# A change to a kernel

A Trainium2 kernel in raw Bass. Each change is traced through the code before it is run; then its result is given, and at the end why.

## The inputs

From the reference program:

~~~python
kernel_name = 'mk_conv_preact_d2_conv_nchw64_r2_238195'
~~~

The reference program's inputs, by name, type and shape:

~~~text
x: float32 [4, 32, 128, 128]
L0_conv_W_in: float32 [255, 32]
L0_conv_W_dw: float32 [85, 1, 3, 3]
L0_conv_fft_weight: float32 [85, 1, 1, 8, 5]
L0_conv_W_out: float32 [32, 85]
L1_conv_W_in: float32 [255, 32]
L1_conv_W_dw: float32 [85, 1, 3, 3]
L1_conv_fft_weight: float32 [85, 1, 1, 8, 5]
L1_conv_W_out: float32 [32, 85]
~~~

## The kernel

This version passes the check below. Parts that the changes do not touch are left out, as marked.

~~~python
from contextlib import ExitStack
import numpy as np
import concourse.bass as bass
import concourse.mybir as mybir
F32 = mybir.dt.float32
F16 = mybir.dt.float16
I32 = mybir.dt.int32
ALU = mybir.AluOpType
ACT = mybir.ActivationFunctionType
AX = mybir.AxisListType
LAYERS = 2
B, C, H, W = 4, 32, 128, 128
HID = 85
P = 8
Q = 4
BW = W // Q
TH, TW = 16, 8
PIX = TH * TW
STRIPS = BW // TW
TPS = H // TH
TPI = STRIPS * TPS
# ... lines 22 to 24 left out
SC = (H + 2) * TW
SW = H * TW
IW = H * BW
GC = Q * HID
# ... lines 29 to 32 left out
SS = XS * WS
EPS = 1e-5
# ... lines 35 to 41 stand in the diff
GROUPS = [((HI, 0, HI), (HI, 1, HI)),
          ((HI, 0, LO), (HI, 1, LO)),
          ((LO, 0, HI), (LO, 1, HI)),
          ((HI, -1, HI), (HI, -1, LO))]
PASSES = [(A, -1), (A, 0), (A, 1), (BB, -1), (BB, 0), (BB, 1), (T, -1)]
NPASS = len(PASSES)
ORDER = (0, 1, -1)
PROJECTIONS = 3
TAPS = 11
PLACED = PROJECTIONS + TAPS
# ... lines 52 to 63 stand in the diff
            return ctx.enter_context(nc.sbuf_tensor(name, shape, dt))
# ... lines 65 to 79 stand in the diff
        wdw = [r[:, 3 * HID:] for r in raw]
        fft = [sb(f"fft{i}", [KH, HID]) for i in range(LAYERS)]
        vh = sb("vh", [128, 9, HID], F16)
        vl = sb("vl", [128, 9, HID], F16)
        wh = sb("wh", [128, 3 * HID], F16)
        wl = sb("wl", [128, 3 * HID], F16)
        amax = sb("amax", [128, LAYERS, 3])
        top = sb("top", [3, LAYERS])
        spread = sb("spread", [3, LAYERS, 3])
# ... lines 89 to 92 left out
        cw = [sb(f"cw{i}", [128, NPASS, HID], F16) for i in range(LAYERS)]
        pw = [sb(f"pw{i}", [128, 2, HID], F16) for i in range(LAYERS)]
        weff = [sb(f"weff{i}", [128, HID]) for i in range(LAYERS)]
        wo = [sb(f"wo{i}", [HID, C]) for i in range(LAYERS)]
        gsc = [sb(f"gsc{i}", [128, 1]) for i in range(LAYERS)]
        osc = [sb(f"osc{i}", [128, 1]) for i in range(LAYERS)]
        st = [sb(f"st{i}", [128, 2 * STRIPS, 6]) for i in range(LAYERS)]
        gathered = sb("gathered", [128, Q, 2 * STRIPS * 6])
        inside = sb("inside", [128, 2])
        mv = sb("mv", [128, len(STATS), 2])
# ... lines 103 to 105 left out
        rstd = sb("rstd", [128, len(STATS)])
        rstd_edge = sb("rstd_edge", [128, len(STATS), 2])
# ... lines 108 to 110 left out
        g = sb("g", [128, 2, GC])
        y32 = sb("y32", [128, 2, GC])
# ... lines 113 to 119 stand in the diff
        ps_u = [bank("ps_u0"), bank("ps_u1")]
        ps_g, ps_z, ps_ft, ps_o = (bank(n) for n in ("ps_g", "ps_z", "ps_ft", "ps_o"))
        s_id = sem("s_id")
        s_basis = sem("s_basis")
        s_fold_in = sem("s_fold_in")
# ... lines 125 to 130 stand in the diff
        s_amax = sem("s_amax")
        s_turned = sem("s_turned")
        s_spread = sem("s_spread")
        s_top = sem("s_top")
# ... lines 135 to 141 stand in the diff
        s_wl = sem("s_wl")
        s_vh = sem("s_vh")
        s_vl = sem("s_vl")
        s_table = sem("s_table")
        s_st = sem("s_st")
        s_sent = sem("s_sent")
        s_gathered = sem("s_gathered")
        s_mv = sem("s_mv")
# ... lines 150 to 155 left out
        s_norm = sem("s_norm")
        s_cleared = sem("s_cleared")
        s_out_edge = sem("s_out_edge")
        s_edge = sem("s_edge")
        s_xn = sem("s_xn")
# ... lines 161 to 167 stand in the diff
        s_z = sem("s_z")
        s_y = sem("s_y")
# ... lines 170 to 176 left out
        s_ft = sem("s_ft")
        s_o = sem("s_o")
        s_res = sem("s_res")
        s_out = [sem(f"s_out{i}") for i in range(2)]
        block = ctx.enter_context(nc.Block())
        def need(eng, semaphore, value):
            if value > 0:
                eng.wait_ge(semaphore, value)
        def steps():
            return range(-LEAD, TILES + DRAIN)
        def live(i, offset):
            return 0 <= i + offset < TILES
        def layer(tile):
            return tile // LT
        def place(strip):
            return strip // (B * STRIPS), strip // STRIPS % B, strip % STRIPS
        def staged(i, parts_of_a_strip):
            if i < 0:
                at = 2 * (i + LEAD)
                return 1, [p for p in parts_of_a_strip.values() if at <= p < at + 2 or i == -1 and p > at]
# ... lines 197 to 232 stand in the diff
            def load_image(b):
                sp.dma_start(x[:, b, :, :].rearrange("p r w -> p (r w)"),
                             x_in[:, b * IW:(b + 1) * IW]).then_inc(s_x[b], 16)
            for k in range(STRIPS):
                rows = H // STRIPS
                sp.dma_start(x[:, 0, rows * k:rows * k + rows, :].rearrange("p r w -> p (r w)"),
                             x_in[:, rows * BW * k:rows * BW * (k + 1)]).then_inc(s_x0[k], 16)
            sp.dma_start(edge[0][:, 0, :, :], edges_in[:, 0, :, :]).then_inc(s_edge_in[0], 16)
            sp.dma_start(bas[:, :, :], basis).then_inc(s_basis, 16)
            sp.dma_start(inv[:, :, :], inverse).then_inc(s_basis, 16)
            for l in range(LAYERS):
                sp.dma_start(wo[l][:, :], w_out[l]).then_inc(s_wo, 16)
# ... lines 245 to 256 stand in the diff
            for strip in (ALL - 2, ALL - 1):
                store(sp, strip)
            for parity in s_out:
                sp.wait_ge(parity, 16 * B * STRIPS // 2)
        @block.tensor
# ... lines 262 to 278 stand in the diff
                at = TW * (1 + TH * (i % TPS) + dy)
                return stack[(i // TPS) % 2][0:rows, kind, q, at:at + PIX]
            def conv(i, q):
                w = cw[layer(i)]
                for m, (kind, dy) in enumerate(PASSES):
                    rows = 3 * C if kind == T else 128
                    mm(ps_s[i % 2][:, HID * q:HID * (q + 1)], pixels(kind, i, q, dy, rows), w[0:rows, m, :],
                       start=(q == 0 and m == 0), stop=False)
            def project(bank, which, i, bands):
                for q in bands:
# ... lines 289 to 310 stand in the diff
                    need(pe, s_f, i - 1)
# ... lines 312 to 325 stand in the diff
                    need(pe, s_gelu, i)
# ... lines 327 to 336 stand in the diff
                    project(ps_u[(i + 3) % 2], 0, i + 3, range(Q)).then_inc(s_u, 1)
                if live(i, 0):
                    project(ps_g, 1, i, range(Q // 2, Q)).then_inc(s_gate, 1)
                    conv(i, 2)
                if live(i, 2):
# ... lines 342 to 347 left out
                    mm(ps_z[:, 0:GC], bas[:, 0, :], ul[:, k, :], start=False, stop=True).then_inc(s_z, 1)
                if live(i, 0):
# ... lines 350 to 352 left out
                    mm(s[:, 0:GC], inv[:, 0, :], yh[:, k, :], start=False, stop=False)
                    mm(s[:, 0:GC], inv[:, 1, :], yh[:, k, :], start=False, stop=False)
                    need(pe, s_yl, i + 1)
                    mm(s[:, 0:GC], inv[:, 0, :], yl[:, k, :], start=False, stop=True).then_inc(s_s, 1)
        @block.scalar
# ... lines 358 to 372 stand in the diff
                return slice(C * group, C * group + C)
            def projection(l, k):
                act.wait_ge(s_wh, l + 1)
# ... lines 376 to 391 stand in the diff
                elif n < PROJECTIONS + 8:
# ... lines 393 to 423 stand in the diff
                    need(act, s_u, i + 4)
                    need(act, s_z, i + 2)
                    nc.scalar.activation(uh[:, k, :], ps_u[k][:, 0:GC], ACT.Copy, scale=US).then_inc(s_uh, 1)
                if live(i, 0):
                    need(act, s_gate, i + 1)
                    need(act, s_f, i - 1)
                    nc.scalar.activation(g[:, i % 2, :], ps_g[:, 0:GC], ACT.Gelu,
                                         scale=gsc[layer(i)][:, 0:1]).then_inc(s_gelu, 1)
                if live(i, 2):
                    need(act, s_y, i + 3)
                    need(act, s_s, i + 1)
                    nc.scalar.activation(yh[:, i % 2, :], y32[:, i % 2, :], ACT.Copy).then_inc(s_yh, 1)
# ... lines 436 to 443 left out
                if 64 <= i < LT - 8 and i % TPS in (0, TPS - 1):
                    placing(1, 2 * (i // TPS - 8) + (i % TPS == TPS - 1))
        @block.gpsimd
        def _(pool):
            nc.gpsimd.memset(power[:, :], -0.5).then_inc(s_power, 1)
            pool.wait_ge(s_power, 1)
# ... lines 450 to 460 stand in the diff
            def root(e):
                pool.wait_ge(s_var, e + 1)
# ... lines 463 to 469 stand in the diff
                pool.wait_ge(s_out_edge, 2 * b + side + 1)
                if side:
                    dst, src = edge[1][C:128, b, 0, :], out_edge[0:128 - C, 1, :]
                else:
# ... lines 474 to 483 stand in the diff
                    need(pool, s_s, i + 1)
                    need(pool, s_yh, i + 3)
                    nc.gpsimd.tensor_tensor(yl[:, k, :], y32[:, k, :], yh[:, k, :], ALU.subtract).then_inc(s_yl, 1)
                for e, at in GATHER.items():
                    if i == at:
                        send(e)
                    if i == at + READ:
                        gather(e)
# ... lines 492 to 494 left out
                if 0 <= strip < B * STRIPS and strip % STRIPS in (0, STRIPS - 1):
                    b, side = strip // STRIPS, strip % STRIPS // (STRIPS - 1)
# ... lines 497 to 501 left out
        def _(dve):
            links = [0]
            v = nc.vector
            def link(ins):
                links[0] += 1
                ins.then_inc(s_chain, 1)
                dve.wait_ge(s_chain, links[0])
            def maxima(l):
                dve.wait_ge(s_w[l], 32)
                for k, (rows, w) in enumerate(((128, win[l]), (128, wdw[l]), (KH, fft[l][:, :]))):
                    last = v.tensor_reduce(amax[0:rows, l, k:k + 1], w, AX.X, ALU.max, apply_absolute_value=True)
                last.then_inc(s_amax, 1)
            def turned(l):
# ... lines 515 to 521 stand in the diff
                v.tensor_scalar(tops[:, l, 0:1], every[:, 0:1], 1e-30, None, ALU.max)
                link(v.tensor_reduce(tops[:, l, 1:2], every[:, 1:3], AX.X, ALU.max))
                link(v.tensor_scalar(tops[:, l, 1:2], tops[:, l, 1:2], 1e-30, None, ALU.max))
                link(v.tensor_scalar(p2[:, l, :].bitcast(I32), tops[:, l, :].bitcast(I32), 0x7F800000, None,
                                     ALU.bitwise_and))
                link(v.reciprocal(ip2[:, l, :], p2[:, l, :]))
                v.tensor_scalar(gsc[l][:, :], p2[:, l, 0:1], 1.0 / SS, None, ALU.mult)
                v.tensor_scalar(osc[l][:, :], p2[:, l, 0:1], p2[:, l, 1:2], 1.0 / SS, ALU.mult, ALU.mult)
            def scale(l):
                v.tensor_scalar(win[l], win[l], ip2[:, l, 0:1], WS, ALU.mult, ALU.mult).then_inc(s_scaled, 1)
            def merge(l):
                taps = wdw[l].rearrange("p (t o) -> p t o", t=9)
                dve.wait_ge(s_scaled, l + 1)
                v.scalar_tensor_tensor(taps, taps, ip2[:, l, 1:2],
                                       win[l][:, None, 0:HID].broadcast_to([128, 9, HID]),
# ... lines 537 to 575 stand in the diff
            def refine(e):
                dve.wait_ge(s_root, e + 1)
                v.tensor_scalar(nr[:, 1:2], nr[:, 0:1], nr[:, 0:1], ve[:, 0:1], ALU.mult, ALU.mult).then_inc(s_nr1, 1)
            def refine_more(e):
                dve.wait_ge(s_nr1, e + 1)
                v.tensor_scalar(nr[:, 2:3], nr[:, 1:2], -0.5, 1.5, ALU.mult, ALU.add).then_inc(s_nr2, 1)
            def inverse_root(e):
                dve.wait_ge(s_nr2, e + 1)
                v.tensor_scalar(rstd[:, e:e + 1], nr[:, 2:3], nr[:, 0:1], XS, ALU.mult, ALU.mult).then_inc(s_rstd, 1)
# ... lines 585 to 598 stand in the diff
                        dve.wait_ge(s_edge_in[min(b, 1)], 16)
# ... lines 600 to 614 stand in the diff
            for i in range(2):
                v.memset(parts[i][:, :, :, 0:TW], 0.0).then_inc(s_zero, 1)
                v.memset(parts[i][:, :, :, SC - TW:SC], 0.0).then_inc(s_zero, 1)
            for l in range(LAYERS):
# ... lines 619 to 646 stand in the diff
                    need(dve, s_s, i)
# ... lines 648 to 667 stand in the diff
                    if part == 0:
                        norm(strip)
                    else:
                        lo_part(strip, ORDER[part // 2 - 1])
                if live(i, 3):
# ... lines 673 to 675 left out
                    v.scalar_tensor_tensor(ul[:, k, :], ps_u[k][:, 0:GC], US, uh[:, k, :],
                                           ALU.mult, ALU.subtract).then_inc(s_ul, 1)
                if live(i, 2):
                    k = i % 2
                    need(dve, s_z, i + 3)
                    need(dve, s_yl, i + 1)
                    v.tensor_tensor(y32[:, k, :].rearrange("p (q o) -> p q o", q=Q),
# ... lines 683 to 695 stand in the diff
def fourier():
    yy, xx = np.meshgrid(np.arange(P), np.arange(P), indexing="ij")
    comps, sources, seen = [], [], set()
    for kh in range(P):
        for kw in range(P // 2 + 1):
# ... lines 701 to 705 left out
            src = [(kh, kw), mirror] if kw in (0, P // 2) else [(kh, kw)]
# ... lines 707 to 715 left out
def constants():
    basis, sources = fourier()
    full = np.zeros((PIX, PIX))
    for pix in range(PIX):
        r, c = divmod(pix, TW)
        full[pix, (r // P) * P * P:(r // P + 1) * P * P] = basis[(r % P) * P + c]
    full *= BS
    def split(m):
        hi = m.astype(np.float16)
        return hi, (m - hi.astype(np.float64)).astype(np.float16)
    fold = np.zeros((KH, 128), np.float32)
# ... lines 727 to 733 stand in the diff
    from concourse.bass_utils import run_bass_kernel_spmd
    x = np.asarray(inputs["x"]).reshape(B, C, H, Q, BW).transpose(3, 1, 0, 2, 4)
    edges = np.zeros((Q, C, B, 2, H), x.dtype)
    edges[1:, :, :, 0] = x[:-1, ..., -1]
    edges[:-1, :, :, 1] = x[1:, ..., 0]
    arrays = {"x": np.ascontiguousarray(x).reshape(Q * C, B * IW), "edges": edges.reshape(Q * C, B, 2, H)}
    for l in range(LAYERS):
        raw = {k: np.asarray(inputs[f"L{l}_conv_{k}"]) for k in ("W_in", "W_dw", "fft_weight", "W_out")}
        w_in = np.tile(raw["W_in"].T, (Q, 1))
        w_dw = np.broadcast_to(raw["W_dw"].reshape(HID, 9).T.reshape(9 * HID), (Q * C, 9 * HID))
        arrays[f"w_raw{l}"] = np.ascontiguousarray(np.concatenate([w_in, w_dw], 1))
        arrays[f"w_fft{l}"] = np.ascontiguousarray(raw["fft_weight"].reshape(HID, -1).T)
        arrays[f"w_out{l}"] = np.ascontiguousarray(raw["W_out"].T)
    arrays.update(constants())
    nc = bacc.Bacc("TRN2", target_bir_lowering=False, num_devices=1)
    ap = {k: nc.dram_tensor("in_" + k, a.shape, mybir.dt.from_np(a.dtype), kind="ExternalInput").ap()
          for k, a in arrays.items()}
# ... lines 751 to 757 stand in the diff
~~~

## The check

Each version is built for the chip and then run in the instruction-level simulator with its race detector on. The run must end, and the outputs must be finite and agree with the reference within bounds. A version can fail by a data race, a semaphore race, a deadlock, NaN or inf, wrong values, a read of memory that it has not written, or a refusal by the build. The simulator fills memory that was never written with NaN and refuses most reads of bytes that still belong to an earlier tile. The race detector takes semaphore waits and drains, with what follows from them, as order. Queue order serves between TensorE's matmuls and transposes, except in the row-tile case below; on another engine it does not order a compute instruction's write after an earlier compute instruction's read, whatever the distance. It also counts as data races, when nothing orders them, two engines on one PSUM bank and 32-partition quadrant, reads included; two matmuls from different row tiles of one tiling mode into one bank and quadrant; and two Pool instructions in which different Q7 cores both read or both write the same 16 partitions, the cores being counted from each operand's start partition. A wait on an engine's compute instruction covers its earlier compute instructions. Most reads of SBUF or PSUM bytes last written under another tensor's name are refused, padding included.

## Change 1, to the kernel above

~~~diff
--- before.py
+++ after.py
@@ -35,7 +35,8 @@
 HI, LO = 0, 1
 LEAD = 3
 DRAIN = 4
-WARM = 40
+WARM = 24
+OUT = 4
 KH = P * (P // 2 + 1)
 A, BB, T = range(3)
 KINDS = 3
@@ -52,12 +53,13 @@
 PAIRS_HI = [(k, q) for k in (0, 1, 3) for q in range(Q)]
 PAIRS_LO = [(2, q) for q in range(Q)]
 THIRDS = [(k, q) for q in range(Q) for k in range(3)]
-FIRST_LOADS = [(PAIRS_HI[i::3], PAIRS_LO[i::3], THIRDS[i::3]) for i in range(3)]
-STATS = [(0, 0), (0, 1), (0, 2), (1, 0), (0, 3), (1, 1), (1, 2), (1, 3)]
-GATHER = {2: 23, 3: 36, 4: 55, 5: 68, 6: 100, 7: 132}
-GATHER[1] = 0
-READ, AGGREGATE = 2, 5
-def build(nc, x_in, edges_in, w_raw, w_fft, w_out, basis, inverse, eye32, fold, sums, y_out):
+PIECES = ((0, 72), (72, H))
+FIRST_LOADS = [(PAIRS_HI[i::2], PAIRS_LO[i::2], THIRDS[i::2]) for i in range(2)]
+STATS = [(0, 0), (0, 1), (1, 0), (0, 2), (1, 1), (0, 3), (1, 2), (1, 3)]
+GATHER = {1: 8, 2: 36, 3: 40, 4: 68, 5: 72, 6: 100, 7: 132}
+READ, AGGREGATE = 1, 4
+SUMMING = {1: range(8), 2: (21, 23, 25, 29, 31, 33, 37, 39), 3: (53, 55, 57, 61, 63, 65, 69, 71)}
+def build(nc, x_in, edges_in, w_raw, w_fft, w_out, basis, inverse, squares, fold, sums, y_out):
     ctx = ExitStack()
     with ctx:
         def sb(name, shape, dt=F32):
@@ -65,15 +67,19 @@
         def sem(name):
             return ctx.enter_context(nc.semaphore(name))
         x = sb("x", [128, B, H, BW])
-        edge = [sb(f"edge{i}", [128, B, 2, H]) for i in range(LAYERS)]
+        edge1 = sb("edge1", [128, B, 2, H])
         out_edge = sb("out_edge", [128, 2, H])
         xn = sb("xn", [128, H, TW + 2])
         parts = [sb(f"parts{i}", [128, 2, 3, SC], F16) for i in range(2)]
         stack = [sb(f"stack{i}", [128, KINDS, Q, SC], F16) for i in range(2)]
         yo = [sb(f"yo{i}", [128, SW]) for i in range(2)]
+        edge = [yo[0][:, :].rearrange("p (b s h) -> p b s h", b=B, s=2), edge1]
         bas = sb("bas", [128, 2, 128], F16)
         inv = sb("inv", [128, 2, 128], F16)
-        id32 = sb("id32", [128, 128])
+        squares_sb = sb("squares_sb", [128, 2, 128])
+        id32, same = squares_sb[:, 0, :], squares_sb[:, 1, :]
+        own = sb("own", [128, Q])
+        apart = sb("apart", [128, Q, 2 * STRIPS * 6])
         fold_sb = sb("fold_sb", [KH, 128])
         raw = [sb(f"raw{i}", [128, 12 * HID]) for i in range(LAYERS)]
         win = [r[:, 0:3 * HID] for r in raw]
@@ -113,7 +119,7 @@
         yh = sb("yh", [128, 2, GC], F16)
         yl = sb("yl", [128, 2, GC], F16)
         f = sb("f", [128, 2, GC])
-        ft = sb("ft", [HID, 4, Q, 128])
+        ft = sb("ft", [HID, 2 * OUT, Q, 128])
         def bank(name):
             return ctx.enter_context(nc.psum_tensor(name, [128, 512], F32))
         ps_s = [bank("ps_s0"), bank("ps_s1")]
@@ -125,6 +131,8 @@
         s_w = [sem(f"s_w{i}") for i in range(LAYERS)]
         s_wo = sem("s_wo")
         s_x0 = [sem(f"s_x0_{i}") for i in range(STRIPS)]
+        s_apart = sem("s_apart")
+        s_joined = sem("s_joined")
         s_x = [sem(f"s_x{i}") for i in range(B)]
         s_edge_in = [sem(f"s_edge_in{i}") for i in range(2)]
         s_zero = sem("s_zero")
@@ -135,7 +143,8 @@
         s_fold = sem("s_fold")
         s_weff = sem("s_weff")
         s_chain = sem("s_chain")
-        s_ready = sem("s_ready")
+        s_projection = sem("s_projection")
+        s_taps = sem("s_taps")
         s_scaled = sem("s_scaled")
         s_merged = sem("s_merged")
         s_wh = sem("s_wh")
@@ -161,7 +170,8 @@
         s_xh = sem("s_xh")
         s_xl = sem("s_xl")
         s_stk = [[sem(f"s_stk_{kind}{i}") for kind in ("pairs", "thirds")] for i in range(2)]
-        s_first = [[sem(f"s_first_{kind}_{i}") for kind in ("pairs", "thirds")] for i in ("act", "pool")]
+        s_first = [[[sem(f"s_first_{by}_{kind}_{i}") for kind in ("pairs", "thirds")] for by in ("sp", "pool")]
+                   for i in range(len(PIECES))]
         s_u = sem("s_u")
         s_uh = sem("s_uh")
         s_ul = sem("s_ul")
@@ -197,36 +207,55 @@
             strip, at = i // TPS + 2, i % TPS
             return strip, [parts_of_a_strip[at]] if at in parts_of_a_strip and strip < ALL else []
         def norms(strip):
-            return strip + 1 + 2 * (strip // STRIPS) + (1 if strip % STRIPS < STRIPS - 1 else 2)
-        def load_pair(eng, strip, load, loaded):
+            return strip + 3 + 2 * (strip // STRIPS) + (1 if strip % STRIPS < STRIPS - 1 else 2)
+        def splits(strip, n):
+            return len(ORDER) * (strip + 1) + n + 1
+        def load_pair(eng, strip, load, loaded, a=0, z=SC):
             k, q = load
             (part, dx, _), (part2, dx2, _) = GROUPS[k]
-            src = parts[strip % 2][C * q:C * q + C, part, dx + 1:dx2 + 2, :]
+            src = parts[strip % 2][C * q:C * q + C, part, dx + 1:dx2 + 2, a:z]
             if dx2 == dx:
-                src = src.broadcast_to([C, 2, SC])
-            eng.dma_start(stack[strip % 2][C * k:C * k + C, A:BB + 1, q, :], src).then_inc(loaded, 16)
-        def load_third(eng, strip, load, loaded):
+                src = src.broadcast_to([C, 2, z - a])
+            eng.dma_start(stack[strip % 2][C * k:C * k + C, A:BB + 1, q, a:z], src).then_inc(loaded, 16)
+        def load_third(eng, strip, load, loaded, a=0, z=SC):
             k, q = load
-            eng.dma_start(stack[strip % 2][C * k:C * k + C, T, q, 0:SC - TW * k],
-                          parts[strip % 2][C * q:C * q + C, LO, 0, TW * k:SC]).then_inc(loaded, 16)
-        def load_strip(eng, strip, loads, loaded):
-            hi, lo, thirds = loads
+            z = min(z, SC - TW * k)
+            eng.dma_start(stack[strip % 2][C * k:C * k + C, T, q, a:z],
+                          parts[strip % 2][C * q:C * q + C, LO, 0, a + TW * k:z + TW * k]).then_inc(loaded, 16)
+        def load_strip(eng, strip):
             need(eng, s_s, (strip - 1) * TPS)
             for k in (0, 1, 3):
                 _, (_, dx, _) = GROUPS[k]
-                eng.wait_ge(s_xh, 3 * strip + ORDER.index(dx) + 1)
+                eng.wait_ge(s_xh, splits(strip, ORDER.index(dx)))
+                for load in PAIRS_HI:
+                    if load[0] == k:
+                        load_pair(eng, strip, load, s_stk[strip % 2][0])
+            eng.wait_ge(s_xl, splits(strip, ORDER.index(1)))
+            for load in PAIRS_LO:
+                load_pair(eng, strip, load, s_stk[strip % 2][0])
+            eng.wait_ge(s_xl, splits(strip, ORDER.index(-1)))
+            for load in THIRDS:
+                load_third(eng, strip, load, s_stk[strip % 2][1])
+        def load_piece(eng, piece, by):
+            (hi, lo, thirds), loaded = FIRST_LOADS[by], s_first[piece][by]
+            first, last = PIECES[piece]
+            a, z = (TW * (1 + first) if first else 0), (TW * (1 + last) if last < H else SC)
+            before = len(ORDER) * piece
+            for k in (0, 1, 3):
+                _, (_, dx, _) = GROUPS[k]
+                eng.wait_ge(s_xh, before + ORDER.index(dx) + 1)
                 for load in hi:
                     if load[0] == k:
-                        load_pair(eng, strip, load, loaded[0])
-            eng.wait_ge(s_xl, 3 * strip + ORDER.index(1) + 1)
+                        load_pair(eng, 0, load, loaded[0], a, z)
+            eng.wait_ge(s_xl, before + ORDER.index(1) + 1)
             for load in lo:
-                load_pair(eng, strip, load, loaded[0])
-            eng.wait_ge(s_xl, 3 * strip + ORDER.index(-1) + 1)
+                load_pair(eng, 0, load, loaded[0], a, z)
+            eng.wait_ge(s_xl, before + ORDER.index(-1) + 1)
             for load in thirds:
-                load_third(eng, strip, load, loaded[1])
+                load_third(eng, 0, load, loaded[1], a - 2 * TW if a else 0, z - 2 * TW if z < SC else SC)
         def store(sp, strip):
             at = (strip - B * STRIPS) * SW
-            sp.wait_ge(s_res, (strip + 1) * TPS // 2)
+            sp.wait_ge(s_res, (strip + 1) * TPS // OUT)
             sp.dma_start(y_out[:, at:at + SW], yo[strip % 2][:, :]).then_inc(s_out[strip % 2], 16)
         @block.sync
         def _(sp):
@@ -245,12 +274,14 @@
             sp.dma_start(raw[1][:, :], w_raw[1]).then_inc(s_w[1], 16)
             sp.dma_start(fft[1][:, :], w_fft[1]).then_inc(s_w[1], 16)
             load_image(1)
-            load_strip(sp, 0, FIRST_LOADS[0], s_stk[0])
-            sp.dma_start(edge[0][:, 1:B, :, :], edges_in[:, 1:B, :, :]).then_inc(s_edge_in[1], 16)
-            load_image(2)
+            for piece in range(len(PIECES)):
+                load_piece(sp, piece, 0)
             for strip in range(1, ALL):
-                load_strip(sp, strip, (PAIRS_HI, PAIRS_LO, THIRDS), s_stk[strip % 2])
+                load_strip(sp, strip)
                 if strip == 1:
+                    sp.dma_start(edge[0][:, 1:B, :, :], edges_in[:, 1:B, :, :]).then_inc(s_edge_in[1], 16)
+                    load_image(2)
+                if strip == 4:
                     load_image(3)
                 if strip >= B * STRIPS + 2:
                     store(sp, strip - 2)
@@ -262,17 +293,25 @@
         def _(pe):
             mm = nc.tensor.matmul
             pe.wait_ge(s_id, 16)
-            for l in range(LAYERS):
+            def weights(l):
                 pe.wait_ge(s_amax, l + 1)
-                nc.tensor.transpose(ps_g[0:3, 128 * l:128 * l + 128], amax[:, l, :], id32[:, :]).then_inc(s_turned, 1)
+                nc.tensor.transpose(ps_g[0:3, 128 * l:128 * l + 128], amax[:, l, :], id32).then_inc(s_turned, 1)
                 if l == 0:
                     pe.wait_ge(s_fold_in, 16)
                 mm(ps_u[l][:, 0:HID], fold_sb[:, :], fft[l][:, :], start=True, stop=True).then_inc(s_fold, 1)
+            def spread_out(l):
                 pe.wait_ge(s_spread, l + 1)
                 mm(ps_z[:, 4 * l:4 * l + 3], ones[:, :], spread[:, l, :], start=True, stop=True).then_inc(s_top, 1)
+            weights(0)
+            pe.wait_ge(s_apart, 1)
+            mm(ps_o[:, 0:Q * 2 * STRIPS * 6], same, apart[:, :, :].rearrange("p q n -> p (q n)"),
+               start=True, stop=True).then_inc(s_joined, 1)
+            spread_out(0)
+            weights(1)
+            spread_out(1)
             pe.wait_ge(s_basis, 32)
             pe.wait_ge(s_wo, 16 * LAYERS)
-            pe.wait_ge(s_xh, len(ORDER))
+            pe.wait_ge(s_xl, len(ORDER))
             for k in range(WARM):
                 mm(ps_ft[:, 0:256], bas[:, 0, :], inv[:, :, :].rearrange("p a n -> p (a n)"), start=True, stop=True)
             def pixels(kind, i, q, dy, rows=128):
@@ -289,22 +328,25 @@
                     t = mm(bank[:, HID * q:HID * (q + 1)], pixels(A, i, q, 0), pw[layer(i)][:, which, :],
                            start=(q == 0), stop=(q == Q - 1))
                 return t
-            def stacks_loaded(strip, kind):
+            def stacks_loaded(tile, kind):
                 def count(loads):
                     return 16 * (len(loads[0] + loads[1]), len(loads[2]))[kind]
-                usual = count((PAIRS_HI, PAIRS_LO, THIRDS))
-                less = 0 if strip % 2 else usual - count(FIRST_LOADS[0])
-                pe.wait_ge(s_stk[strip % 2][kind], (strip // 2 + 1) * usual - less)
+                strip = tile // TPS
                 if strip == 0:
-                    for k in (1, 2):
-                        pe.wait_ge(s_first[k - 1][kind], count(FIRST_LOADS[k]))
+                    for by in range(2):
+                        pe.wait_ge(s_first[tile // (TPS // 2)][by][kind], count(FIRST_LOADS[by]))
+                else:
+                    pe.wait_ge(s_stk[strip % 2][kind], (strip + 1) // 2 * count((PAIRS_HI, PAIRS_LO, THIRDS)))
+            def begins(tile):
+                return tile % TPS == 0 or tile == TPS // 2
             for i in steps():
                 if live(i, 0):
                     need(pe, s_f, i - 1)
-                    if i % TPS == 0:
-                        stacks_loaded(i // TPS, 1)
+                    if begins(i):
+                        stacks_loaded(i, 1)
                     if i % LT == 0:
-                        pe.wait_ge(s_ready, PLACED * (layer(i) + 1))
+                        pe.wait_ge(s_projection, PROJECTIONS * (layer(i) + 1))
+                        pe.wait_ge(s_taps, TAPS * (layer(i) + 1))
                     conv(i, 0)
                 if live(i, -2):
                     k = i % 2
@@ -312,14 +354,15 @@
                     need(pe, s_ft, i - 2)
                     for q in range(Q):
                         t = nc.tensor.transpose(ps_ft[0:HID, q * 128:(q + 1) * 128],
-                                                f[:, k, HID * q:HID * (q + 1)], id32[:, :])
+                                                f[:, k, HID * q:HID * (q + 1)], id32)
                     t.then_inc(s_ftp, 1)
-                if live(i, -4) and i % 2 == 0:
-                    k = (i - 4) % 4
-                    need(pe, s_ft, i - 2)
-                    need(pe, s_res, (i - 4) // 2)
+                if live(i, -6) and i % OUT == 2:
+                    tile = i - 6
+                    k = tile % (2 * OUT)
+                    need(pe, s_ft, tile + OUT)
+                    need(pe, s_res, tile // OUT)
                     for q in range(Q):
-                        o = mm(ps_o[C * q:C * q + C, 0:256], wo[layer(i - 4)][:, :], ft[:, k:k + 2, q, :],
+                        o = mm(ps_o[C * q:C * q + C, :], wo[layer(tile)][:, :], ft[:, k:k + OUT, q, :],
                                start=True, stop=True)
                     o.then_inc(s_o, 1)
                 if live(i, 0):
@@ -327,10 +370,10 @@
                     project(ps_g, 1, i, range(Q // 2))
                     conv(i, 1)
                 if live(i, 3):
-                    if (i + 3) % TPS == 0:
-                        stacks_loaded((i + 3) // TPS, 0)
+                    if begins(i + 3):
+                        stacks_loaded(i + 3, 0)
                     if (i + 3) % LT == 0:
-                        pe.wait_ge(s_ready, PLACED * layer(i + 3) + PROJECTIONS)
+                        pe.wait_ge(s_projection, PROJECTIONS * (layer(i + 3) + 1))
                         pe.wait_ge(s_weff, LAYERS)
                     need(pe, s_uh, i + 2)
                     need(pe, s_ul, i + 2)
@@ -358,15 +401,16 @@
         def _(act):
             act.dma_start(raw[0][:, :], w_raw[0]).then_inc(s_w[0], 16)
             act.dma_start(fft[0][:, :], w_fft[0]).then_inc(s_w[0], 16)
-            act.dma_start(id32[:, :], eye32).then_inc(s_id, 16)
+            act.dma_start(squares_sb[:, :, :], squares).then_inc(s_id, 16)
             act.dma_start(fold_sb[:, :], fold).then_inc(s_fold_in, 16)
             def hi_of_projection(l):
                 act.wait_ge(s_scaled, l + 1)
-                need(act, s_ready, PLACED * l)
+                need(act, s_projection, PROJECTIONS * l)
                 need(act, s_wl, l)
                 nc.scalar.activation(wh[:, :], win[l], ACT.Copy).then_inc(s_wh, 1)
             def hi_of_taps(l):
                 act.wait_ge(s_merged, l + 1)
+                need(act, s_taps, TAPS * l)
                 need(act, s_vl, l)
                 nc.scalar.activation(vh[:, :, :].rearrange("p t o -> p (t o)"), wdw[l], ACT.Copy).then_inc(s_vh, 1)
             def rows(group):
@@ -376,16 +420,16 @@
                 act.wait_ge(s_wl, l + 1)
                 w = (wh, wl, wh)[k]
                 nc.scalar.activation(pw[l][rows(k), :, :], w[rows(k), HID:3 * HID].rearrange("p (a o) -> p a o", a=2),
-                                     ACT.Copy).then_inc(s_ready, 1)
+                                     ACT.Copy).then_inc(s_projection, 1)
             def taps(l, kind, k):
                 act.wait_ge(s_vh, l + 1)
                 act.wait_ge(s_vl, l + 1)
                 _, dx, part = GROUPS[k][kind]
                 nc.scalar.activation(cw[l][rows(k), 3 * kind:3 * kind + 3, :], (vh, vl)[part][rows(k), dx + 1::3, :],
-                                     ACT.Copy).then_inc(s_ready, 1)
+                                     ACT.Copy).then_inc(s_taps, 1)
             def third(l, k):
                 act.wait_ge(s_vh, l + 1)
-                nc.scalar.activation(cw[l][rows(k), 6, :], vh[rows(k), 3 * k, :], ACT.Copy).then_inc(s_ready, 1)
+                nc.scalar.activation(cw[l][rows(k), 6, :], vh[rows(k), 3 * k, :], ACT.Copy).then_inc(s_taps, 1)
             def placing(l, n):
                 if n < PROJECTIONS:
                     projection(l, n)
@@ -393,31 +437,36 @@
                     taps(l, (n - PROJECTIONS) // 4, (n - PROJECTIONS) % 4)
                 else:
                     third(l, n - PROJECTIONS - 8)
+            def hi(strip, dx, rows):
+                nc.scalar.activation(
+                    parts[strip % 2][:, HI, 1 + dx, TW:TW + SW].rearrange("p (r w) -> p r w", w=TW)[:, rows],
+                    xn[:, rows, 1 + dx:1 + dx + TW], ACT.Copy).then_inc(s_xh, 1)
             def hi_part(strip, dx):
                 act.wait_ge(s_xn, norms(strip))
                 if dx == ORDER[0]:
                     need(act, s_s, (strip - 2) * TPS + 1)
-                nc.scalar.activation(
-                    parts[strip % 2][:, HI, 1 + dx, TW:TW + SW].rearrange("p (r w) -> p r w", w=TW),
-                    xn[:, :, 1 + dx:1 + dx + TW], ACT.Copy).then_inc(s_xh, 1)
+                hi(strip, dx, slice(0, H))
+            def hi_piece(piece):
+                act.wait_ge(s_xn, 2 * piece + 2)
+                for dx in ORDER:
+                    hi(0, dx, slice(*PIECES[piece]))
             act.wait_ge(s_table, 1)
             nc.scalar.activation(table[:, :], table[:, :], ACT.Gelu)
             act.wait_ge(s_zero, 4 + LAYERS)
+            hi_piece(0)
             hi_of_projection(0)
             hi_of_taps(0)
-            for n in range(PLACED):
+            hi_piece(1)
+            for n in (*range(PROJECTIONS), *range(PLACED - 3, PLACED)):
                 placing(0, n)
-            for dx in ORDER:
-                hi_part(0, dx)
-            load_strip(act, 0, FIRST_LOADS[1], s_first[0])
             for i in steps():
                 if i < 0:
                     for part in staged(i, {1: 1, 3: 3, 5: 5})[1]:
                         hi_part(1, ORDER[part // 2])
                 if live(i, -2):
                     need(act, s_ftp, i - 1)
-                    need(act, s_o, (i - 6) // 2 + 1)
-                    nc.scalar.activation(ft[:, (i - 2) % 4, :, :].rearrange("p q n -> p (q n)"), ps_ft[0:HID, 0:Q * 128],
+                    need(act, s_o, (i - 2 - 2 * OUT) // OUT + 1)
+                    nc.scalar.activation(ft[:, (i - 2) % (2 * OUT), :, :].rearrange("p q n -> p (q n)"), ps_ft[0:HID, 0:Q * 128],
                                          ACT.Copy).then_inc(s_ft, 1)
                 if live(i, 3):
                     k = (i + 3) % 2
@@ -450,11 +499,11 @@
             nc.gpsimd.memset(edge[1][:, :, :, :], 0.0).then_inc(s_cleared, 1)
             def send(e):
                 l, b = STATS[e]
-                pool.wait_ge(s_st, e + 1)
+                pool.wait_ge(s_st, e)
                 pool.dma_start(sums[e], st[l][:, :, :].rearrange("p a b -> p (a b)")).then_inc(s_sent, 16)
             def gather(e):
-                pool.wait_ge(s_sent, 16 * (e + 1))
-                need(pool, s_mv, e)
+                pool.wait_ge(s_sent, 16 * e)
+                pool.wait_ge(s_mv, e)
                 for q in range(Q):
                     pool.dma_start(gathered[C * q:C * q + C, :, :],
                                    sums[e].rearrange("(q c) n -> c q n", q=Q)).then_inc(s_gathered, 16)
@@ -463,7 +512,7 @@
                 nc.gpsimd.tensor_tensor(nr[:, 0:1], ve[:, :], power[:, :], ALU.pow).then_inc(s_root, 1)
             def edge_out(b, side):
                 strip = STRIPS * b + (STRIPS - 1) * side
-                pool.wait_ge(s_res, (strip + 1) * TPS // 2)
+                pool.wait_ge(s_res, (strip + 1) * TPS // OUT)
                 need(pool, s_edge, 16 * (2 * b + side - 1))
                 nc.gpsimd.tensor_copy(out_edge[:, side, :], x[:, b, :, (BW - 1) * side]).then_inc(s_out_edge, 1)
             def edge_across(b, side):
@@ -474,10 +523,9 @@
                     pool.wait_ge(s_cleared, 1)
                     dst, src = edge[1][0:128 - C, b, 1, :], out_edge[C:128, 0, :]
                 pool.dma_start(dst, src).then_inc(s_edge, 16)
-            send(0)
-            gather(0)
             root(0)
-            load_strip(pool, 0, FIRST_LOADS[2], s_first[1])
+            for piece in range(len(PIECES)):
+                load_piece(pool, piece, 1)
             for i in steps():
                 if live(i, 2):
                     k = i % 2
@@ -515,7 +563,7 @@
                 dve.wait_ge(s_turned, l + 1)
                 link(v.tensor_reduce(top[:, l:l + 1], ps_g[0:3, 128 * l:128 * l + 128], AX.X, ALU.max))
                 dve.wait_ge(s_id, 16)
-                v.tensor_scalar(spread[:, l, :], id32[0:3, 0:3], top[:, l:l + 1], None, ALU.mult).then_inc(s_spread, 1)
+                v.tensor_scalar(spread[:, l, :], squares_sb[0:3, 0, 0:3], top[:, l:l + 1], None, ALU.mult).then_inc(s_spread, 1)
             def scales(l):
                 dve.wait_ge(s_top, l + 1)
                 every = ps_z[:, 4 * l:4 * l + 3]
@@ -537,39 +585,60 @@
                                        ALU.mult, ALU.mult).then_inc(s_merged, 1)
             def lo_of_projection(l):
                 dve.wait_ge(s_wh, l + 1)
-                need(dve, s_ready, PLACED * l)
+                need(dve, s_projection, PROJECTIONS * l)
                 v.tensor_tensor(wl[:, :], win[l], wh[:, :], ALU.subtract).then_inc(s_wl, 1)
             def lo_of_taps(l):
                 dve.wait_ge(s_vh, l + 1)
+                need(dve, s_taps, TAPS * l)
                 v.tensor_tensor(vl[:, :, :], wdw[l].rearrange("p (t o) -> p t o", t=9), vh[:, :, :],
                                 ALU.subtract).then_inc(s_vl, 1)
             def spectrum(l):
                 dve.wait_ge(s_fold, l + 1)
                 v.tensor_scalar(weff[l][:, :], ps_u[l][:, 0:HID], ip2[:, l, 1:2], 1.0 / (BS * BS * US),
                                 ALU.mult, ALU.mult).then_inc(s_weff, 1)
+            def first_taps():
+                dve.wait_ge(s_vl, 1)
+                for kind in (A, BB):
+                    for k in range(4):
+                        _, dx, part = GROUPS[k][kind]
+                        v.tensor_copy(cw[0][C * k:C * k + C, 3 * kind:3 * kind + 3, :],
+                                      (vh, vl)[part][C * k:C * k + C, dx + 1::3, :]).then_inc(s_taps, 1)
             def image_stats(b, n):
                 rows = H // (2 * STRIPS)
-                e = STATS.index((0, b))
                 if b == 0:
                     dve.wait_ge(s_x0[n // 2], 16)
                 elif n == 0:
                     dve.wait_ge(s_x[b], 16)
-                    dve.wait_ge(s_sent, 16 * (STATS.index((0, b - 1)) + 1))
+                    if b == 1:
+                        dve.wait_ge(s_apart, 1)
+                    else:
+                        dve.wait_ge(s_sent, 16 * STATS.index((0, b - 1)))
                 last = v.bn_stats(st[0][:, n, :], x[:, b, rows * n:rows * n + rows, :].rearrange("p r w -> p (r w)"))
                 if n == 2 * STRIPS - 1:
-                    last.then_inc(s_st, 1)
+                    if b == 0:
+                        link(last)
+                    else:
+                        last.then_inc(s_st, 1)
+            def part_bands():
+                v.tensor_tensor(apart[:, :, :],
+                                st[0][:, :, :].rearrange("p a b -> p (a b)")[:, None, :].broadcast_to([128, Q, 2 * STRIPS * 6]),
+                                own[:, :, None].broadcast_to([128, Q, 2 * STRIPS * 6]), ALU.mult).then_inc(s_apart, 1)
             def strip_stats(strip):
                 _, b, k = place(strip)
                 if k == 0 and b > 0:
-                    dve.wait_ge(s_sent, 16 * (STATS.index((1, b - 1)) + 1))
+                    dve.wait_ge(s_sent, 16 * STATS.index((1, b - 1)))
                 for h in range(2):
                     row = H // 2 * h
                     last = v.bn_stats(st[1][:, 2 * k + h, :], x[:, b, row:row + H // 2, TW * k:TW * k + TW])
                 if k == STRIPS - 1:
                     last.then_inc(s_st, 1)
             def aggregate(e):
-                dve.wait_ge(s_gathered, 16 * Q * (e + 1))
-                v.bn_aggr(mv[:, e, :], gathered[:, :, :].rearrange("p a b -> p (a b)")).then_inc(s_mv, 1)
+                if e == 0:
+                    dve.wait_ge(s_joined, 1)
+                    v.bn_aggr(mv[:, 0, :], ps_o[:, 0:Q * 2 * STRIPS * 6]).then_inc(s_mv, 1)
+                else:
+                    dve.wait_ge(s_gathered, 16 * Q * e)
+                    v.bn_aggr(mv[:, e, :], gathered[:, :, :].rearrange("p a b -> p (a b)")).then_inc(s_mv, 1)
             def variance(e):
                 dve.wait_ge(s_mv, e + 1)
                 v.tensor_scalar(ve[:, :], mv[:, e, 1:2], EPS, None, ALU.add).then_inc(s_var, 1)
@@ -585,14 +654,12 @@
             def edge_root(e):
                 dve.wait_ge(s_rstd, e + 1)
                 v.tensor_scalar(rstd_edge[:, e, :], inside[:, :], rstd[:, e:e + 1], None, ALU.mult).then_inc(s_norm, 1)
-            NORMALIZING = [aggregate, variance, refine, refine_more, inverse_root, edge_root]
-            def norm(strip):
+            NORMALIZING = [(aggregate,), (variance,), (refine, refine_more), (inverse_root, edge_root)]
+            def normalize(strip, rows):
                 l, b, k = place(strip)
                 e = STATS.index((l, b))
-                dve.wait_ge(s_norm, e + 1)
-                need(dve, s_xl, 3 * strip)
                 left, right = (1 if k == 0 else 0), TW + (1 if k == STRIPS - 1 else 2)
-                v.tensor_scalar(xn[:, :, left:right], x[:, b, :, TW * k + left - 1:TW * k + right - 1],
+                v.tensor_scalar(xn[:, rows, left:right], x[:, b, rows, TW * k + left - 1:TW * k + right - 1],
                                 mv[:, e, 0:1], rstd[:, e:e + 1], ALU.subtract, ALU.mult).then_inc(s_xn, 1)
                 if k in (0, STRIPS - 1):
                     if l == 0:
@@ -600,15 +667,30 @@
                     else:
                         dve.wait_ge(s_edge, 16 * 2 * (b + 1))
                     side = 0 if k == 0 else 1
-                    v.tensor_scalar(xn[:, :, (TW + 1) * side], edge[l][:, b, side, :],
+                    v.tensor_scalar(xn[:, rows, (TW + 1) * side], edge[l][:, b, side, rows],
                                     mv[:, e, 0:1], rstd_edge[:, e, side:side + 1],
                                     ALU.subtract, ALU.mult).then_inc(s_xn, 1)
+            def norm(strip):
+                l, b, _ = place(strip)
+                dve.wait_ge(s_norm, STATS.index((l, b)) + 1)
+                dve.wait_ge(s_xl, splits(strip - 1, len(ORDER) - 1))
+                normalize(strip, slice(0, H))
+            def norm_piece(piece):
+                dve.wait_ge(s_norm, 1)
+                normalize(0, slice(*PIECES[piece]))
+            def lo(strip, dx, rows):
+                part = parts[strip % 2][:, :, 1 + dx, TW:TW + SW].rearrange("p a (r w) -> p a r w", w=TW)
+                v.tensor_tensor(part[:, LO, rows], xn[:, rows, 1 + dx:1 + dx + TW], part[:, HI, rows],
+                                ALU.subtract).then_inc(s_xl, 1)
             def lo_part(strip, dx):
                 dve.wait_ge(s_xn, norms(strip))
-                dve.wait_ge(s_xh, 3 * strip + ORDER.index(dx) + 1)
-                part = parts[strip % 2][:, :, 1 + dx, TW:TW + SW].rearrange("p a (r w) -> p a r w", w=TW)
-                v.tensor_tensor(part[:, LO], xn[:, :, 1 + dx:1 + dx + TW], part[:, HI],
-                                ALU.subtract).then_inc(s_xl, 1)
+                dve.wait_ge(s_xh, splits(strip, ORDER.index(dx)))
+                lo(strip, dx, slice(0, H))
+            def lo_piece(piece):
+                dve.wait_ge(s_xn, 2 * piece + 2)
+                for dx in ORDER:
+                    dve.wait_ge(s_xh, len(ORDER) * piece + ORDER.index(dx) + 1)
+                    lo(0, dx, slice(*PIECES[piece]))
             v.memset(table[:, :], 0.0).then_inc(s_table, 1)
             v.memset(ones[:, :], 1.0)
             link(v.memset(amax[:, :, :], 0.0))
@@ -619,28 +701,39 @@
                 v.memset(pw[l][:, :, :], 0.0).then_inc(s_zero, 1)
             link(v.memset(inside[:, :], 1.0))
             v.memset(inside[0:C, 0:1], 0.0)
-            link(v.memset(inside[128 - C:128, 1:2], 0.0))
+            v.memset(inside[128 - C:128, 1:2], 0.0)
+            link(v.memset(own[:, :], 0.0))
+            for q in range(Q):
+                last = v.memset(own[C * q:C * q + C, q:q + 1], 1.0)
+            link(last)
+            for n in range(4):
+                image_stats(0, n)
             maxima(0)
-            for n, between in enumerate((None, None, lambda: turned(0), None, lambda: scales(0), lambda: scale(0),
-                                         None, None)):
-                if between:
-                    between()
+            for n in range(4, 2 * STRIPS):
                 image_stats(0, n)
+            part_bands()
+            turned(0)
+            aggregate(0)
+            variance(0)
+            scales(0)
+            refine(0)
+            refine_more(0)
+            inverse_root(0)
+            edge_root(0)
+            norm_piece(0)
+            scale(0)
             merge(0)
-            spectrum(0)
+            lo_piece(0)
+            norm_piece(1)
             lo_of_projection(0)
             lo_of_taps(0)
+            lo_piece(1)
+            first_taps()
+            spectrum(0)
             maxima(1)
             turned(1)
             scales(1)
             spectrum(1)
-            for piece in NORMALIZING:
-                piece(0)
-            norm(0)
-            for dx in ORDER:
-                lo_part(0, dx)
-            for n in range(2 * STRIPS):
-                image_stats(1, n)
             for i in steps():
                 if live(i, -1):
                     k = (i - 1) % 2
@@ -648,20 +741,20 @@
                     need(dve, s_gelu, i)
                     need(dve, s_ftp, i - 2)
                     v.tensor_tensor(f[:, k, :], ps_s[k][:, 0:GC], g[:, k, :], ALU.mult).then_inc(s_f, 1)
-                if live(i, -5) and i % 2 == 1:
-                    tile = i - 5
+                if live(i, -7) and i % OUT == 3:
+                    tile = i - 7
                     l, b, k = place(tile // TPS)
                     row = TH * (tile % TPS)
-                    need(dve, s_o, tile // 2 + 1)
+                    need(dve, s_o, tile // OUT + 1)
                     if l == LAYERS - 1 and tile % TPS == 0:
                         need(dve, s_out[k % 2], 16 * ((tile // TPS - B * STRIPS) // 2))
-                    xv = x[:, b, row:row + 2 * TH, TW * k:TW * k + TW]
-                    staging = yo[k % 2][:, TW * row:TW * (row + 2 * TH)].rearrange("p (r w) -> p r w", w=TW)
+                    xv = x[:, b, row:row + OUT * TH, TW * k:TW * k + TW]
+                    staging = yo[k % 2][:, TW * row:TW * (row + OUT * TH)].rearrange("p (r w) -> p r w", w=TW)
                     v.scalar_tensor_tensor(xv if l + 1 < LAYERS else staging,
-                                           ps_o[:, 0:256].rearrange("p (r w) -> p r w", w=TW),
+                                           ps_o[:, :].rearrange("p (r w) -> p r w", w=TW),
                                            osc[l][:, 0:1], xv, ALU.mult, ALU.add).then_inc(s_res, 1)
                     if l + 1 < LAYERS and i % TPS == 3:
-                        dve.wait_ge(s_res, tile // 2 + 1)
+                        dve.wait_ge(s_res, tile // OUT + 1)
                         strip_stats(tile // TPS)
                 strip, mine = staged(i, {0: 0, 2: 2, 4: 4, 6: 6})
                 for part in mine:
@@ -683,13 +776,13 @@
                                     ps_z[:, 0:GC].rearrange("p (q o) -> p q o", q=Q),
                                     weff[layer(i + 2)][:, None, :].broadcast_to([128, Q, HID]),
                                     ALU.mult).then_inc(s_y, 1)
-                for b in (2, 3):
-                    at = i - TPI * (b - 2)
-                    if at in (1, 5, 7, 9, 13, 15, 17, 21):
-                        image_stats(b, (1, 5, 7, 9, 13, 15, 17, 21).index(at))
+                for b, beside in SUMMING.items():
+                    if i in beside:
+                        image_stats(b, beside.index(i))
                 for e, at in GATHER.items():
                     if 0 <= i - at - AGGREGATE < len(NORMALIZING):
-                        NORMALIZING[i - at - AGGREGATE](e)
+                        for piece in NORMALIZING[i - at - AGGREGATE]:
+                            piece(e)
                 for piece, at in ((scale, 39), (merge, 47), (lo_of_projection, 55), (lo_of_taps, 63)):
                     if i == at:
                         piece(1)
@@ -727,7 +820,7 @@
     for k, src in enumerate(sources):
         for kh, kw in src:
             fold[kh * (P // 2 + 1) + kw, [k, P * P + k]] += 1.0 / len(src)
-    return {"basis": np.stack(split(full), 1), "inverse": np.stack(split(full.T), 1), "eye32": np.eye(128, dtype=np.float32),
+    return {"basis": np.stack(split(full), 1), "inverse": np.stack(split(full.T), 1), "squares": np.stack([np.eye(128), np.tile(np.eye(C), (Q, Q))], 1).astype(np.float32),
             "fold": fold}
 def kernel(**inputs):
     import concourse.bacc as bacc
@@ -751,7 +844,7 @@
     y = nc.dram_tensor("out_y", (Q * C, B * IW), F32, kind="ExternalOutput").ap()
     sums = [nc.dram_tensor(f"sums{e}", (128, 2 * STRIPS * 6), F32, kind="Internal").ap() for e in range(len(STATS))]
     per_layer = [[ap[f"{k}{l}"] for l in range(LAYERS)] for k in ("w_raw", "w_fft", "w_out")]
-    build(nc, ap["x"], ap["edges"], *per_layer, ap["basis"], ap["inverse"], ap["eye32"], ap["fold"], sums, y)
+    build(nc, ap["x"], ap["edges"], *per_layer, ap["basis"], ap["inverse"], ap["squares"], ap["fold"], sums, y)
     got = run_bass_kernel_spmd(nc, [{"in_" + k: a for k, a in arrays.items()}], core_ids=[0])
     y = got.results[0]["out_y"].reshape(Q, C, B, STRIPS, H, TW)
     return np.ascontiguousarray(y.transpose(2, 1, 4, 0, 3, 5)).reshape(B, C, H, W)
~~~

### Trace

1. The hunks in order.
- Constants: `WARM` 24, `OUT = 4`, `PIECES`, two-way `FIRST_LOADS`, new `STATS`, `GATHER`, `AGGREGATE`, `SUMMING`.
- Buffers: `edge[0]` becomes a view of `yo[0]`; `squares_sb`, `own`, `apart` are new; `ft` gets 8 slots.
- Semaphores: `s_apart`, `s_joined`, `s_projection`, `s_taps`, and `s_first` per piece and issuer.
- Helpers: `norms`, `splits`, `load_piece`, `load_strip`.
- SP: two pieces; the edges and images 2 and 3 come later.
- PE: `weights`, joining matmul into `ps_o`, `begins`, output matmul over 4 tiles.
- ACT: `hi_piece`, fewer placings, `ft` by 8.
- Pool: `send(0)` and `gather(0)` go; `load_piece` comes.
- DVE: new start order, `first_taps`, `part_bands`, paired `NORMALIZING`, output by four.
- Host: `squares`.

2. Space, in bytes per partition. `x` 65536, `edge1` 4096, `out_edge` 1024, `xn` 5120, `parts` 24960, `stack` 49920, `yo` 8192: 158848. `bas` and `inv` 1024, `squares_sb` 1024, `own` 16, `apart` 768, `fold_sb` 512: 162192. `raw` 8160, `fft` 680, `vh/vl` 3060, `wh/wl` 1020, `cw` 2380, `pw` 680, `weff` and `wo` 936, `st` 384, `gathered` 768: 180260. `g`, `y32`, `f` 8160 and four F16 buffers of 1360: 193860. `ft` 16384: 210244. `ones` and small tensors, some declared in unseen lines, add roughly 1 KiB. The Trainium skill (SBUF) gives about 208 KiB, 212992. It appears to fit with one to two KiB left; rounding of small tensors leaves some doubt.

3. Does `edge[0]` collide with `yo[0]`? The view is 4*2*128 = 1024 = `SW`, under one tensor name. Layer 0 reads end with norm(15) at i=104; the following `lo_part` waits `s_xn` at `norms(15)`. The first `yo[0]` write is tile 128, at i=135, later on DVE. Both edge DMAs are waited through `s_edge_in`. Closed.

4. Counts for strip 0. Each piece raises `s_xn` by 2, `s_xh` by 3, `s_xl` by 3. `norms(1)` = 1+3+0+1 = 5; actual 4+1. `norms(3)` = 8; actual 4+1+1+2. `norms(4)` = 10; actual 8+2. `splits(1,0)` = 7, one after the six of strip 0. norm(1) waits `s_xl` 6, which implies all `s_xh`, so `xn` is free.

5. Piece extents, with TW=8. Piece 0 pairs fill columns 0 to 73*8. Tile 3 with dy=1 ends at 66*8. Thirds fill to 71*8; tile 3 with dy=-1 ends at 64*8. Their source reaches at most 73*8, where piece 1 writes begin. Piece 1 thirds start at 71*8 and end at SC-8k, at or past the 128*8 that tile 7 needs. The padding memsets come through `s_zero` before ACT's `s_xh` and before DVE's `s_xl`. No hole, no overlap.

6. Stack waits. `begins` is true at tiles 0 and 4, so `s_first[0]` and then `s_first[1]` are awaited, 128 for pairs and 96 for thirds, for each issuer. Later strips have `s_stk` from SP alone: strip 1 one full count, strip 2 `(3)//2` = 1, strip 3 two. Strip 3 loads start only after `s_s` 16, so they cannot fill strip 1's wait.

7. Suspicion: `hi_part(2, 0)` guards `parts[0]` with `s_s` 1, but tile 0 now waits only for piece 0. Can piece 1 DMAs still be reading? At ACT step 1, `need(act, s_u, i + 4)` demands 5, the projection of tile 4, before which PE ran `stacks_loaded(4, 0)`. All piece 1 pairs are then in. The ACT call for i>=0 is in left-out lines; the DVE keys and the printed `{1: 1, 3: 3, 5: 5}` indicate step 1 or later. LO with dx=0 is written at DVE step 2 after `s_s` 2, which follows PE's tile 4 projection. Thirds read only LO dx=-1, rewritten at step 6 after `s_s` 6, past tile 4's `stacks_loaded(4, 1)`. Closed as printed.

8. The joining matmul. `apart[p,q,n]` is `st[p,n]` where p is in band q, else 0; `same` is 1 where p and m agree mod 32. The result is `st[32q + m%32, n]`, what `gather` delivered. 192 F32 columns fit one bank. `own` is linked, `st[0]` is linked by the last `image_stats(0, 7)`, and `squares_sb` is awaited by `s_id`. `bn_aggr` takes one PSUM input, which VectorE may read. PE rewrites `ps_o` at i=6, after `s_xl` 3, which follows the aggregate on DVE.

9. Start deadlock? PE blocks in `weights(1)` until `maxima(1)`. Besides the loads and its own earlier work, DVE before that needs only `s_turned` 1, `s_joined`, `s_top` 1, `s_root`, ACT's pieces, `s_wh` 1, `s_vh` 1 and `s_fold` 1. ACT order is hi_piece(0), projection, taps, hi_piece(1). DVE meets it with norm 0, scale, merge, lo 0, norm 1, lo of projection, lo of taps, lo 1. Pool's `root(0)` needs only `s_var`. No cycle. Bank reuse: `ps_g` is rewritten after `s_spread` 1, `ps_z` after `s_spread` 2, both past DVE's reads.

10. `s_taps` has two engines incrementing. Layer 0 gets 8 from DVE and 3 from ACT; PE waits for 11, all of them. Layer 1 increments follow `hi_of_taps(1)`, which waits for 11. `cw` is covered: 4 groups of 32 rows for A and BB, 96 rows for T. `first_taps` waits `s_vl`, and `s_vh` was waited in `lo_of_taps`. Rewriting `vh` and `vl` waits for 11.

11. Output by four. PE at i=6 takes tiles 0..3, N=512, one bank; `s_ft` 4. The last is i=258 with tile 252, DVE at 259, the final step. ACT's tile 8 waits `s_o` 1. `ps_o` reuse waits `s_res`, group by group. Strip 0 ends at i=11, as before, with `s_res` 2 = 8//4; stores and `edge_out` use the same division.

12. Statistics. `s_st` rises at DVE steps 7, 35, 39, 67, 71, 99, 131; sends follow at 8, 36, 40, 68, 72, 100, 132, in `STATS` order. Aggregates end at 15 for strip 4 (norm at 16), 47 for strip 8 (48), 79 for strip 12 (80). `st[0]` reuse at 21 and 53 waits 16 and 48. `s_sent` and `s_gathered` never have two users in flight, since each gather waits for its send and the earlier aggregate. Pool's later `root` calls are in left-out lines.

13. Image 2 is issued after strip 1 and needed at i=21; image 3 after strip 4, needed at i=53. Neither load depends on the DVE step that needs it.

14. No fault is certain. The riskiest new access is strip 2 overwriting `parts[0]` while piece 1 loads; `need(act, s_u, i + 4)` closes it. Residual doubt lies in the tight SBUF total and the unseen step keys. The forecast is a pass.

Verdict before the run: it passes the check (chance of passing: 80 in 100).

### Result

The version failed with a semaphore race.

~~~text
SemaphoreRace: Pool (I-20185) waits for semaphore $148 s_edge >= 96, which can be met by Pool (I-20079) (incremented it to 96) and also by Pool (I-20111) (incremented it to 112): on hardware the wait may pass after either.
~~~

## Trying a fix

`edge_across` raises `s_edge` by 16 for each edge, numbered 2 * b + side. The refused wait for 96 is `edge_out(3, 1)`: 16 * (6 + 1 - 1), six transfers. I-20079 brings the sixth, edge 5; I-20111 brings edge 6, already issued and not counted. Nothing printed orders edge 6 after edge 5, since `edge_out(3, 0)` waits only for 80. Formerly the gather for e = 6, at step 102, likely followed edge 5's issue, and its completion reached Pool through `root(6)` before edge 6. `READ` 1 moves that gather to step 101, likely ahead of edge 5; the step keys are left out. The wait must count every issued edge. Doing so in `edge_out` also orders successive transfers, which protects DVE's wait for 96 in `normalize`; `READ` stays.

~~~diff
--- before.py
+++ after.py
@@ -514,5 +514,5 @@
                 strip = STRIPS * b + (STRIPS - 1) * side
                 pool.wait_ge(s_res, (strip + 1) * TPS // OUT)
-                need(pool, s_edge, 16 * (2 * b + side - 1))
+                need(pool, s_edge, 16 * (2 * b + side))
                 nc.gpsimd.tensor_copy(out_edge[:, side, :], x[:, b, :, (BW - 1) * side]).then_inc(s_out_edge, 1)
             def edge_across(b, side):
~~~

Edge j now starts after all j earlier increments, so neither this wait nor DVE's waits for 32 * (b + 1) leave an unordered increment that could fill them. The maximum becomes 112, seven transfers issued before the last `edge_out`. A deadlock would need `edge_out` to precede the previous `edge_across`; the shared `strip` in Pool's loop makes that unlikely. No space changes. A later fault hidden by this first stop is the main risk. Chance of passing: 82 in 100.

The patched version passed the check.

The run confirms that counting every issued edge removes the reported race, in the simulator; the patched version was not run on a chip. It cures the fault and gives up the overlap of each edge copy with the previous transfer. The gather and `root` order rests on left-out lines and was not tested. "The wait must count every issued edge" is too strong: a wait before the `dma_start` in `edge_across` could order the transfers instead.

## Why change 1 failed

For a wait for at least a count, an uncounted increment is safe if it is ordered after the wait or after the increments counted; edge 6 was neither. The Trainium skill (DMA) agrees that two DMAs in flight on one semaphore can fill a count early. Likely only the place of the gather for e = 6, behind edge 5 in the queue, protected the line before, and `READ` 1 took it away. On a chip, edge 5 might still read `out_edge[:, 1, :]` as `tensor_copy` overwrites it, though the long gap makes that improbable.

The trace in hindsight. Step 11 touched the place and went past it: "stores and `edge_out` use the same division". It checked the `s_res` count and not the next line, the wait on `s_edge`. Step 12 asked the right question, two users in flight, of `s_sent` and `s_gathered`, and did not ask it of `s_edge`. Step 1 listed `AGGREGATE` among the changed constants and left out `READ`, which went from 2 to 1 on the same line.

With `GATHER` and `READ` printed, the last send before strip 12's edge is at 100 and its gather at 101, while strip 11 finishes at 99, so cover for its transfer was in doubt. Step 14 named the `parts[0]` reuse as riskiest and missed this. Step 2's doubt about space is settled: the patched version passed the check, and its one changed line leaves every buffer as it was.

To carry over. When a change moves DMAs or their waits on a queue, recheck every wait, on that queue or on another engine, against the increments of its semaphore that it does not count. It is free of this race if each increment it leaves out is ordered after those it counts, or after the wait itself.
